# A change to a kernel

A Trainium2 kernel in Tile for eight cores. Each change is traced through the code before it is run; then its result is given, and at the end why.

## The inputs

From the reference program:

~~~python
kernel_name = 'mk_decoder_postln_d1_seqx_r2_06634d'
~~~

The reference program's inputs, by name, type and shape, before any split over the cores:

~~~text
x: bfloat16 [8, 512, 512]
ctx_2048: bfloat16 [8, 512, 1024]
mask_BxS2_fk1: bfloat16 [8, 512]
L0_attn_pos: bfloat16 [1023, 1, 512]
L0_attn_in_proj_weight: bfloat16 [1536, 512]
L0_attn_in_proj_bias: bfloat16 [1536]
L0_attn_pos_proj_weight: bfloat16 [512, 512]
L0_attn_pos_proj_bias: bfloat16 [512]
L0_attn_out_proj_weight: bfloat16 [512, 512]
L0_attn_out_proj_bias: bfloat16 [512]
L0_attn_r_w_bias: bfloat16 [16, 32]
L0_attn_r_r_bias: bfloat16 [16, 32]
L0_xattn_W_src: bfloat16 [1024, 1024]
L0_xattn_b_src: bfloat16 [1024]
L0_xattn_W_tgt: bfloat16 [512, 512]
L0_xattn_b_tgt: bfloat16 [512]
L0_xattn_W_out: bfloat16 [512, 1024]
L0_xattn_b_out: bfloat16 [512]
L0_ffn_w1: bfloat16 [2048, 512]
L0_ffn_b1: bfloat16 [2048]
L0_ffn_w2: bfloat16 [512, 2048]
L0_ffn_b2: bfloat16 [512]
~~~

## The kernel

This version passes the check below. Lines that stand in the diff are not repeated here, as marked.

~~~python
import numpy as np
import ml_dtypes
import concourse.bass as bass
from concourse import mybir
F32 = mybir.dt.float32
BF = mybir.dt.bfloat16
F16 = mybir.dt.float16
ALU = mybir.AluOpType
ACT = mybir.ActivationFunctionType
AX = mybir.AxisListType
ALL8 = ("core_a", "core_b", "hbm")
GROUPS = [list(range(8))]
def input_shard_spec():
    return {
        "x": (None, ALL8, None),
        "ctx_2048": (ALL8, None, None),
        "mask_BxS2_fk1": (ALL8, None),
        "L0_attn_pos_proj_bias": (ALL8,),
        "L0_attn_pos_proj_weight": (ALL8, None),
        "L0_attn_out_proj_weight": (ALL8, None),
        "L0_xattn_W_src": (ALL8, None),
        "L0_xattn_W_tgt": (ALL8, None),
        "L0_xattn_W_out": (ALL8, None),
        "L0_ffn_w1": (ALL8, None),
        "L0_ffn_w2": (None, ALL8),
    }
def _consts():
    bf = ml_dtypes.bfloat16
    ident = np.eye(128, dtype=np.float32).astype(bf)
    rel = np.zeros((128, 4, 4, 4, 8), np.float32)
    for hg in range(4):
        for h4 in range(4):
            for j in range(8):
                rel[hg * 32 + h4 * 8 + j, h4, hg, :, j] = 1.0
    ind = np.zeros((128, 128), np.float32)
    for q in range(128):
        ind[(q % 32) // 8, q] = 1.0
    neg = np.zeros((128, 16, 4, 8), np.float32)
    for p in range(4):
        neg[p] = -1e30
        neg[p, :, p, :] = 0.0
# ... lines 42 to 48 stand in the diff
    out = outs[0]
    c_ident, c_rest = _consts()
    d_ident = nc.inline_tensor(c_ident, name="c_ident")
    d_rest = nc.inline_tensor(c_rest, name="c_rest")
    from contextlib import ExitStack
    with ExitStack() as es:
# ... lines 55 to 66 stand in the diff
        natI = P.tile([128, 12, 512], BF, name="natI", tag="gA")
        wi = ins["L0_attn_in_proj_weight"]
        def load_i(c):
            nc.sync.dma_start(
                out=natI[:, 4 * c : 4 * c + 4, :],
                in_=wi[512 * c : 512 * c + 512, :].rearrange("(m p) e -> p m e", p=128),
            )
        for i in range(4):
            nc.scalar.dma_start(
                out=xn[:, i, :],
                in_=ins["x"][:, 16 * i : 16 * i + 16, :].rearrange("t s e -> s t e"),
            )
        load_i(0)
        brow = P.tile([64, 128], BF, name="brow")
        def bload(r0, n, src, eng=None):
            (eng or nc.sync).dma_start(out=brow[r0 : r0 + n, :], in_=src.rearrange("(c p) -> c p", p=128))
        bload(0, 8, ins["L0_attn_in_proj_bias"][0:1024], nc.scalar)
# ... lines 84 to 90 stand in the diff
        for k in range(2):
            nc.scalar.dma_start(
                out=brow[16:17, 64 * k : 64 * k + 64],
                in_=ins["L0_attn_pos_proj_bias"][:].rearrange("(o p) -> o p", o=1),
            )
        load_i(2)
        rows = P.tile([1, 4, 512], BF, name="rows")
        def rload(k, src, eng):
            eng.dma_start(out=rows[:, k, :], in_=src.rearrange("(o p) -> o p", o=1))
# ... lines 100 to 111 stand in the diff
        nc.sync.dma_start(out=natC[64:128, :], in_=ins["L0_xattn_W_tgt"][:, :])
        ctxn = P.tile([128, 4, 1024], BF, name="ctxn", tag="gC")
        nc.sync.dma_start(out=ctxn[:], in_=ins["ctx_2048"][0, :, :].rearrange("(i p) f -> p i f", p=128))
        natD = natW[:, 512:1024]
        nc.sync.dma_start(out=natD[0:64, :], in_=ins["L0_xattn_W_out"][:, 0:512])
        nc.sync.dma_start(out=natD[64:128, :], in_=ins["L0_xattn_W_out"][:, 512:1024])
        nat1 = natW[:, 1024:2048].rearrange("p (a e) -> p a e", a=2)
        nc.sync.dma_start(out=nat1, in_=ins["L0_ffn_w1"][:, :].rearrange("(a p) e -> p a e", p=128))
        nat2 = natW[:, 2048:3072].rearrange("p (d h) -> p d h", d=4)
        nc.sync.dma_start(out=nat2, in_=ins["L0_ffn_w2"][:, :].rearrange("(d p) h -> p d h", p=128))
        brow2 = P.tile([64, 128], BF, name="brow2")
        def bload2(r0, n, src):
            nc.sync.dma_start(out=brow2[r0 : r0 + n, :], in_=src.rearrange("(c p) -> c p", p=128))
        bload2(0, 4, ins["L0_xattn_b_src"][0:512])
        bload2(4, 4, ins["L0_xattn_b_tgt"][:])
        bload2(8, 16, ins["L0_ffn_b1"][:])
        bload2(24, 4, ins["mask_BxS2_fk1"][0, :])
        rload(1, ins["L0_attn_out_proj_bias"][:], nc.sync)
        rload(2, ins["L0_xattn_b_src"][512:1024], nc.sync)
        rload(3, ins["L0_xattn_b_out"][:], nc.sync)
        maskb = P.tile([128, 512], BF, name="maskb")
# ... lines 133 to 142 stand in the diff
        def evac(dst, src):
            flip[0] ^= 1
            if flip[0]:
# ... lines 146 to 156 stand in the diff
            return t
# ... lines 158 to 171 stand in the diff
        bqw = P.tile([128, 4], F32, name="bqw")
# ... lines 173 to 179 stand in the diff
        vS = P.tile([128, 4, 512], BF, name="vS", tag="t2")
        for m in range(4):
            ps = psb()
            for e in range(4):
                nc.tensor.matmul(ps[:], wI[:, e, 128 * m : 128 * m + 128], xT[:, e, :], start=(e == 0), stop=(e == 3))
            nc.scalar.activation(qT[:, m, :], ps[:], ACT.Identity, bias=bqw[:, m : m + 1])
            nc.vector.tensor_scalar(qrT[:, m, :], ps[:], bqr[:, m : m + 1], None, ALU.add)
        posT = P.tile([128, 4, 16], BF, name="posT")
        t = tp([posn[0:15, 128 * e : 128 * e + 128] for e in range(4)])
        nc.vector.tensor_copy(posT[:, :, 0:15], t[:, :, 0:15])
        sP = P.tile([128, 4, 2, 64], BF, name="sP")
        t = tp([natP[:, 128 * e : 128 * e + 128] for e in range(4)])
        nc.vector.tensor_copy(sP[:, :, 0, :], t[:, :, 0:64])
        nc.scalar.copy(sP[:, :, 1, :], t[:, :, 0:64])
        pps = PS.tile([128, 16], F32, name="pps", tag="ps")
        for e in range(4):
            nc.tensor.matmul(pps[:, 0:15], sP[:, e, :, :].rearrange("p a f -> p (a f)"), posT[:, e, 0:15], start=(e == 0), stop=(e == 3))
        pmine = P.tile([128, 16], BF, name="pmine")
# ... lines 198 to 203 stand in the diff
        sD = P.tile([128, 4, 128], BF, name="sD", tag="u3")
        s1 = P.tile([128, 4, 256], BF, name="s1", tag="u1")
        s2 = P.tile([128, 2, 512], F16, name="s2", tag="u2")
        wSrc = P.tile([128, 8, 8, 128], BF, name="wSrc", tag="gW")
        wO = P.tile([128, 8, 4, 64], BF, name="wO")
        wT = P.tile([128, 4, 8, 64], BF, name="wT")
# ... lines 210 to 215 stand in the diff
            ps = psb()
# ... lines 217 to 226 stand in the diff
        t = tp([nat1[:, a, 128 * e : 128 * e + 128] for e in range(4) for a in range(2)])
        nc.vector.tensor_copy(s1[:].rearrange("p e (a f) -> p (e a) f", a=2)[:, 0:4, :], t[:, 0:4, :])
        nc.scalar.copy(s1[:].rearrange("p e (a f) -> p (e a) f", a=2)[:, 4:8, :], t[:, 4:8, :])
        n2 = natW[:, 2048:3072]
        m2 = P.tile([128, 1024], F32, name="m2", tag="t3")
        ss2 = P.tile([128, 1024], F32, name="ss2", tag="t4")
        q2 = P.tile([128, 4, 256], F16, name="q2", tag="t5")
        nc.vector.scalar_tensor_tensor(ss2[:], n2, -1.0, n2, ALU.mult, ALU.max)
        nc.vector.tensor_scalar(m2[:], ss2[:], 1.5 * 2.0**-6, 2.0**28, ALU.max, ALU.mult)
        nc.vector.scalar_tensor_tensor(ss2[:], n2, 256.0, m2[:], ALU.mult, ALU.add)
# ... lines 237 to 243 stand in the diff
        nc.vector.tensor_copy(s2[:, 0, :], t[:, 0:4, :].rearrange("p a b -> p (a b)"))
# ... lines 245 to 255 stand in the diff
                (wD, sD, "R p e f -> S p R e f"),
                (w1, s1, "R p e f -> S p R e f"),
                (w2, s2, "R p e f -> S p R e f"),
            ]
            incs = []
            for k, (d, s, pat) in enumerate(sends):
# ... lines 262 to 335 stand in the diff
                    for j in range(4):
# ... lines 337 to 343 stand in the diff
                            tile_position=(32 * j, 32 * r),
                        )
# ... lines 346 to 352 stand in the diff
            nc.vector.bn_stats(st[:], r)
            mv = W4.tile([128, 2], F32, name="mv")
            nc.vector.bn_aggr(mv[:], st[:])
            rstd = W4.tile([128, 1], F32, name="rstd")
            ve = W4.tile([128, 1], F32, name="ve")
            nc.vector.tensor_scalar(ve[:], mv[:, 1:2], 1e-5, None, ALU.add)
            nc.gpsimd.tensor_tensor(rstd[:], ve[:], mhalf[:], ALU.pow)
            if act:
                nmr = W4.tile([128, 1], F32, name="nmr")
                nc.vector.scalar_tensor_tensor(nmr[:], mv[:, 0:1], -1.0, rstd[:], ALU.mult, ALU.mult)
                nc.scalar.activation(dst, r, ACT.Identity, bias=nmr[:], scale=rstd[:])
            else:
                nc.vector.tensor_scalar(dst, r, mv[:, 0:1], rstd[:], ALU.subtract, ALU.mult)
        sA = P.tile([128, 8, 4, 64], BF, name="sA", tag="t5")
        xA = P.tile([128, 4, 8, 64], BF, name="xA")
        for i in range(4):
            ps = psb()
            nc.tensor.matmul(ps[:], one1[:], rows[:, 1, :], start=True, stop=False, skip_group_check=True)
            for e in range(4):
                nc.tensor.matmul(
                    ps[:, 128 * e : 128 * e + 128], xT[:, e, 128 * i : 128 * i + 128], ident[:],
                    start=False, stop=False, skip_group_check=True,
# ... lines 375 to 457 stand in the diff
            nc.tensor.matmul(ps[:], one1[:], rows[:, 3, :], start=True, stop=False, skip_group_check=True)
            for e in range(4):
                x1t = xA[:, e, 2 * i : 2 * i + 2, :].rearrange("p r f -> p (r f)")
                nc.tensor.matmul(ps[:], x1t, wD[:, :, e, 0:64], start=False, stop=False, skip_group_check=True)
                nc.tensor.matmul(ps[:, 128 * e : 128 * e + 128], x1t, ident[:], start=False, stop=False, skip_group_check=True)
            for e in range(4):
                nc.tensor.matmul(ps[:], updT[:, e, 128 * i : 128 * i + 128], wD[:, :, e, 64:128], start=False, stop=(e == 3), skip_group_check=True)
            layernorm(ps[:], x2[:, i, :], act=True)
            t = tp([x2[:, i, 128 * e : 128 * e + 128] for e in range(4)])
            evac(x2T[:, :, 128 * i : 128 * i + 128], t[:])
        b1a = P.tile([128, 16], F32, name="b1a")
        nc.vector.tensor_scalar(b1a[:], bU[:, 8:24], 256.0, None, ALU.mult)
        b1b = P.tile([128, 16], F32, name="b1b")
        nc.vector.tensor_scalar(b1b[:], bU[:, 8:24], 2.0**28, None, ALU.mult)
# ... lines 472 to 490 stand in the diff
                    nc.tensor.matmul(ps[:], hq[:, c, 128 * i : 128 * i + 128], w2[:, c // 2, c % 2, :], start=(c == 0), stop=(c == 15))
                o16 = W4.tile([128, 512], F16, name="o16", tag="h0")
                nc.vector.scalar_tensor_tensor(o16[:], ps[:], 2.0**-16, b2q[:], ALU.mult, ALU.add)
                r3 = W4.tile([128, 512], F32, name="r3", tag="f0")
                nc.vector.tensor_tensor(r3[:], o16[:], x2[:, i, :], ALU.add)
                x3 = P.tile([128, 512], BF, name=f"x3_{i}", tag=f"u{i}")
                layernorm(r3[:], x3[:])
                fin = P.tile([128, 8, 512], BF, name=f"fin{i}", tag=("gA", "gB", "gC", "gD")[i])
                with tc.collective(replica_groups=GROUPS, shared_outs=[fin[:]], sems=1) as cc:
                    inc = cc.remote_dma_broadcast_einops(fin[:], x3[:], remote_sem=cc.sems[0], repeat="R p f -> S p R f")
                    cc.wait_inc(cc.sems[0], inc, acquire=[fin[:]])
                nc.sync.dma_start(out=out[:, 128 * i : 128 * i + 128, :].rearrange("r p f -> p r f"), in_=fin[:])
~~~

## The check

Each version is built for the chip and then run in the instruction-level simulator with its race detector on. The run must end, and the outputs must be finite and agree with the reference within bounds. A version can fail by a data race, a semaphore race, a deadlock, NaN or inf, wrong values, a read of memory that it has not written, or a refusal by the build. The simulator fills memory that was never written with NaN and refuses most reads of bytes that still belong to an earlier tile. Tile gives a tile its slot at its first write; tiles of one tag take their slots in the order in which the code first writes them, while other ready work may be reordered; a deadlock over slots is found when the kernel is built. The race detector takes semaphore waits and drains, with what follows from them, as order. Queue order serves between TensorE's matmuls and transposes, except in the row-tile case below; on another engine it does not order a compute instruction's write after an earlier compute instruction's read, whatever the distance. It also counts as data races, when nothing orders them, two engines on one PSUM bank and 32-partition quadrant, reads included; two matmuls from different row tiles of one tiling mode into one bank and quadrant; and two Pool instructions in which different Q7 cores both read or both write the same 16 partitions, the cores being counted from each operand's start partition. A wait on an engine's compute instruction covers its earlier compute instructions. Most reads of SBUF or PSUM bytes last written under another tensor's name are refused, padding included.

## Change 1, to the kernel above

~~~diff
--- before.py
+++ after.py
@@ -42,7 +42,11 @@
     bm = np.zeros((128, 32), np.float32)
     for h4 in range(4):
         bm[32 * h4 : 32 * h4 + 32, 8 * h4 : 8 * h4 + 8] = 1.0
-    rest = np.concatenate([ind, bm, rel.reshape(128, 512), neg.reshape(128, 512)], axis=1)
+    bo = np.zeros((128, 4, 8), np.float32)
+    for m in range(4):
+        bo[0:64, m, 2 * m] = 1.0
+        bo[64:128, m, 2 * m + 1] = 1.0
+    rest = np.concatenate([ind, bm, rel.reshape(128, 512), neg.reshape(128, 512), bo.reshape(128, 32)], axis=1)
     return ident, rest.astype(bf)
 def kernel(tc, ins, outs):
     nc = tc.nc
@@ -55,12 +59,13 @@
         P = es.enter_context(tc.sbuf_pool(name="persist", bufs=1))
         W2 = es.enter_context(tc.sbuf_pool(name="work2", bufs=2))
         W4 = es.enter_context(tc.sbuf_pool(name="work4", bufs=4))
-        PS = es.enter_context(tc.psum_pool(name="ps", bufs=4))
-        PB = es.enter_context(tc.psum_pool(name="pb", bufs=4))
+        PS = es.enter_context(tc.psum_pool(name="ps", bufs=3))
+        PB = es.enter_context(tc.psum_pool(name="pb", bufs=2))
+        PT = es.enter_context(tc.psum_pool(name="pt", bufs=1))
         def psb(name="ps"):
             return PS.tile([128, 512], F32, name=name, tag="ps")
-        def psc(name="sc"):
-            return PB.tile([128, 512], F32, name=name, tag="sc")
+        def psc(name="st", dt=F32):
+            return PB.tile([128, 2, 512], dt, name=name, tag="st")
         ident = P.tile([128, 128], BF, name="ident")
         nc.sync.dma_start(out=ident[:], in_=d_ident[:, :])
         xn = P.tile([128, 4, 512], BF, name="xn", tag="t5")
@@ -84,7 +89,7 @@
         bload(8, 4, ins["L0_attn_r_w_bias"][:, :].rearrange("h d -> (h d)"), nc.scalar)
         bload(12, 4, ins["L0_attn_r_r_bias"][:, :].rearrange("h d -> (h d)"), nc.scalar)
         load_i(1)
-        natP = P.tile([64, 512], BF, name="natP")
+        natP = P.tile([64, 512], BF, name="natP", tag="np")
         nc.sync.dma_start(out=natP[:], in_=ins["L0_attn_pos_proj_weight"][:, :])
         posn = P.tile([16, 512], BF, name="posn")
         nc.sync.dma_start(out=posn[0:15, :], in_=ins["L0_attn_pos"][0:15, :, :].rearrange("r o e -> r (o e)"))
@@ -100,12 +105,13 @@
         rload(0, ins["L0_attn_in_proj_bias"][1024:1536], nc.scalar)
         natS = P.tile([128, 1024], BF, name="natS", tag="u4")
         nc.sync.dma_start(out=natS[:], in_=ins["L0_xattn_W_src"][:, :])
-        crest = P.tile([128, 1184], BF, name="crest")
+        crest = P.tile([128, 1216], BF, name="crest")
         nc.sync.dma_start(out=crest[:], in_=d_rest[:, :])
         cind = crest[:, 0:128]
         cbm = crest[:, 128:160]
         crel = crest[:, 160:672].rearrange("p (r c) -> p r c", r=4)
         cneg = crest[:, 672:1184]
+        cbo = crest[:, 1184:1216].rearrange("p (m h) -> p m h", m=4)
         natW = P.tile([128, 3072], BF, name="natW", tag="t6")
         natC = natW[:, 0:512]
         nc.sync.dma_start(out=natC[0:64, :], in_=ins["L0_attn_out_proj_weight"][:, :])
@@ -133,10 +139,12 @@
         nc.sync.dma_start(out=maskb[:], in_=ins["mask_BxS2_fk1"][0, :].partition_broadcast(128))
         b2b = P.tile([128, 512], BF, name="b2b")
         nc.sync.dma_start(out=b2b[:], in_=ins["L0_ffn_b2"][:].partition_broadcast(128))
-        b2q = P.tile([128, 512], F16, name="b2q")
+        b2q = P.tile([128, 512], F16, name="b2q", tag="np")
         nc.gpsimd.tensor_copy(b2q[:], b2b[:])
         one1 = P.tile([1, 128], BF, name="one1")
         nc.vector.memset(one1[:], 1.0)
+        one8 = P.tile([8, 1], BF, name="one8")
+        nc.vector.memset(one8[:], 1.0)
         mhalf = P.tile([128, 1], F32, name="mhalf")
         nc.vector.memset(mhalf[:], -0.5)
         flip = [0]
@@ -146,11 +154,11 @@
                 nc.vector.tensor_copy(dst, src)
             else:
                 nc.scalar.copy(dst, src)
-        def tp(blocks, pool=None):
-            if pool is None:
-                t = PS.tile([128, len(blocks), 128], BF, name="tp", tag="ps")
+        def tp(blocks, wide=False):
+            if wide:
+                t = PB.tile([128, len(blocks), 128], BF, name="tpw", tag="st")
             else:
-                t = PB.tile([128, len(blocks), 128], BF, name="tpb", tag="sc")
+                t = PT.tile([128, len(blocks), 128], BF, name="tp", tag="tp")
             for k, b in enumerate(blocks):
                 n = b.shape[0]
                 nc.tensor.transpose(t[:, k, 0:n], b, ident[0:n, 0:n])
@@ -158,14 +166,14 @@
         wI = P.tile([128, 4, 1536], BF, name="wI", tag="gB")
         xT = P.tile([128, 4, 512], BF, name="xT")
         def in_t(m):
-            t = tp([natI[:, m, 128 * e : 128 * e + 128] for e in range(4)], PB if m % 2 else None)
+            t = tp([natI[:, m, 128 * e : 128 * e + 128] for e in range(4)], m % 3 > 0)
             evac(wI[:, :, 128 * m : 128 * m + 128], t[:])
         for i in range(4):
-            t = tp([xn[:, i, 128 * e : 128 * e + 128] for e in range(4)], PB if i % 2 else None)
+            t = tp([xn[:, i, 128 * e : 128 * e + 128] for e in range(4)], i % 3 > 0)
             evac(xT[:, :, 128 * i : 128 * i + 128], t[:])
         for m in range(4):
             in_t(m)
-        bt_ps = PS.tile([128, 17], BF, name="bt_ps", tag="ps")
+        bt_ps = PT.tile([128, 17], BF, name="bt_ps", tag="tp")
         nc.tensor.transpose(bt_ps[:, 0:17], brow[0:17, :], ident[0:17, 0:17])
         bT = P.tile([128, 17], F32, name="bT")
         nc.vector.tensor_copy(bT[:], bt_ps[:])
@@ -173,7 +181,7 @@
         nc.vector.tensor_tensor(bqw[:], bT[:, 0:4], bT[:, 8:12], ALU.add)
         bqr = P.tile([128, 4], F32, name="bqr")
         nc.vector.tensor_tensor(bqr[:], bT[:, 0:4], bT[:, 12:16], ALU.add)
-        qq = P.tile([128, 2, 4, 512], BF, name="qq")
+        qq = P.tile([128, 2, 4, 512], BF, name="qq", tag="qq")
         qT = qq[:, 0, :, :]
         qrT = qq[:, 1, :, :]
         kT = P.tile([128, 4, 512], BF, name="kT", tag="t1")
@@ -198,6 +206,9 @@
         nc.vector.memset(pmine[:], 0.0)
         nc.vector.tensor_scalar(pmine[:, 0:15], pps[:, 0:15], bT[:, 16:17], None, ALU.add)
         pall = P.tile([128, 8, 16], BF, name="pall")
+        with tc.collective(replica_groups=GROUPS, shared_outs=[pall[:]], sems=1) as cc:
+            inc = cc.remote_dma_broadcast_einops(pall[:], pmine[:], remote_sem=cc.sems[0], repeat="R p f -> S p R f")
+            cc.wait_inc(cc.sems[0], inc, acquire=[pall[:]])
         sSrc = P.tile([128, 8, 128], BF, name="sSrc", tag="u0")
         sO = P.tile([128, 4, 64], BF, name="sO")
         sT = P.tile([128, 4, 64], BF, name="sT")
@@ -210,6 +221,9 @@
         wD = P.tile([128, 8, 4, 128], BF, name="wD")
         w1 = P.tile([128, 8, 4, 256], BF, name="w1")
         w2 = P.tile([128, 8, 2, 512], F16, name="w2")
+        t = tp([natS[:, 128 * f : 128 * f + 128] for f in range(8)], True)
+        nc.vector.tensor_copy(sSrc[:, 0:4, :], t[:, 0:4, :])
+        nc.scalar.copy(sSrc[:, 4:8, :], t[:, 4:8, :])
         for m in range(4, 8):
             in_t(m)
         for m in range(4):
@@ -217,10 +231,76 @@
             for e in range(4):
                 nc.tensor.matmul(ps[:], wI[:, e, 512 + 128 * m : 512 + 128 * m + 128], xT[:, e, :], start=(e == 0), stop=(e == 3))
             nc.scalar.activation(kT[:, m, :], ps[:], ACT.Identity, bias=bT[:, 4 + m : 5 + m])
-        t = tp([natS[:, 128 * f : 128 * f + 128] for f in range(8)])
-        nc.vector.tensor_copy(sSrc[:, 0:4, :], t[:, 0:4, :])
-        nc.scalar.copy(sSrc[:, 4:8, :], t[:, 4:8, :])
-        t = tp([natC[:, 128 * f : 128 * f + 128] for f in range(4)] + [natD[:, 128 * f : 128 * f + 128] for f in range(4)])
+        psb15 = P.tile([128, 4, 15], BF, name="psb15")
+        pbd = P.tile([128, 8, 4, 4, 8], BF, name="pbd")
+        pav = pall[:].rearrange("p (g a) f -> p g a f", a=2)
+        for a in range(2):
+            nc.vector.tensor_copy(psb15[64 * a : 64 * a + 64, :, :], pav[64 * a : 64 * a + 64, :, a, 0:15])
+        for i in range(8):
+            nc.vector.tensor_tensor(
+                pbd[:, i, :, :, :],
+                psb15[:, :, 7 - i : 15 - i].unsqueeze(2).to_broadcast([128, 4, 4, 8]),
+                cbm.rearrange("p (h j) -> p h j", h=4).unsqueeze(1).to_broadcast([128, 4, 4, 8]),
+                ALU.mult,
+            )
+        hps = psb("hps")
+        hv = hps[:].rearrange("p (s t) -> p t s", t=8)
+        for hg in range(4):
+            qv = qrT[:, hg, :].rearrange("p (s t) -> p t s", t=8)
+            for i in range(8):
+                nc.tensor.matmul(
+                    hv[32 * hg : 32 * hg + 32, i, :], pbd[:, i, hg, :, :].rearrange("p h j -> p (h j)"), qv[:, i, :], start=True, stop=True
+                )
+        hsb = P.tile([128, 512], BF, name="hsb")
+        nc.vector.tensor_copy(hsb[:], hps[:])
+        ctxT = P.tile([128, 4, 512], BF, name="ctxT", tag="t3")
+        scale1 = float(1.0 / np.sqrt(32.0))
+        pT = P.tile([128, 4, 512], BF, name="pT", tag="t4")
+        for rr in range(2):
+            st = psc("sps")
+            for r in (2 * rr, 2 * rr + 1):
+                sp = st[:, r % 2, :]
+                nc.tensor.matmul(sp, cind, cneg, start=True, stop=False, skip_group_check=True)
+                for i in range(4):
+                    nc.tensor.matmul(
+                        sp[:, 128 * i : 128 * i + 128], hsb[:, 128 * i : 128 * i + 128], crel[:, r, :],
+                        start=False, stop=False, skip_group_check=True,
+                    )
+                for i in range(4):
+                    for hg in range(4):
+                        for j in range(4):
+                            tok = slice(128 * i + 32 * j, 128 * i + 32 * j + 32)
+                            co = 128 * i + 32 * hg
+                            nc.tensor.matmul(
+                                sp[32 * j : 32 * j + 32, co : co + 32],
+                                qT[32 * r : 32 * r + 32, hg, tok], kT[32 * r : 32 * r + 32, hg, tok],
+                                start=False, stop=True, skip_group_check=True,
+                                tile_position=(32 * r, 32 * j),
+                            )
+                s3 = sp.rearrange("p (g k) -> p g k", k=32)
+                mx = W2.tile([128, 16], F32, name="mx")
+                nc.vector.tensor_reduce(mx[:], s3, AX.X, ALU.max)
+                d = W4.tile([128, 16, 32], F32, name="dsub", tag="f0")
+                nc.vector.tensor_tensor(d[:], s3, mx[:].unsqueeze(2).to_broadcast([128, 16, 32]), ALU.subtract)
+                ex = W2.tile([128, 16, 32], F32, name="ex", tag="ex")
+                nc.scalar.activation(ex[:], d[:], ACT.Exp, scale=scale1)
+                sm = W2.tile([128, 16], F32, name="sm")
+                nc.vector.tensor_reduce(sm[:], ex[:], AX.X, ALU.add)
+                rs = W2.tile([128, 16], F32, name="rs")
+                nc.vector.reciprocal(rs[:], sm[:])
+                pn = W4.tile([128, 16, 32], BF, name="pn", tag="h0")
+                eng = nc.gpsimd if r < 2 else nc.vector
+                eng.tensor_tensor(pn[:], ex[:], rs[:].unsqueeze(2).to_broadcast([128, 16, 32]), ALU.mult)
+                nc.vector.transpose(pT[:, r, :], pn[:].rearrange("p g k -> p (g k)"))
+        for m in range(8, 12):
+            in_t(m)
+        for i in range(4):
+            ps = psb()
+            nc.tensor.matmul(ps[:], one1[:], rows[:, 0, :], start=True, stop=False)
+            for e in range(4):
+                nc.tensor.matmul(ps[:], xT[:, e, 128 * i : 128 * i + 128], wI[:, e, 1024:1536], start=False, stop=(e == 3))
+            evac(vS[:, i, :], ps[:])
+        t = tp([natC[:, 128 * f : 128 * f + 128] for f in range(4)] + [natD[:, 128 * f : 128 * f + 128] for f in range(4)], True)
         nc.vector.tensor_copy(sO[:], t[:, 0:4, 0:64])
         nc.vector.tensor_copy(sT[:], t[:, 0:4, 64:128])
         nc.scalar.copy(sD[:], t[:, 4:8, :])
@@ -237,7 +317,7 @@
         nc.vector.tensor_tensor(q2[:].rearrange("p d h -> p (d h)"), m2[:], ss2[:], ALU.subtract)
         ident16 = P.tile([128, 128], F16, name="ident16")
         nc.vector.tensor_copy(ident16[:], ident[:])
-        t = PS.tile([128, 8, 128], F16, name="tp2", tag="ps")
+        t = PB.tile([128, 8, 128], F16, name="tp2", tag="st")
         for a in range(2):
             for d in range(4):
                 nc.tensor.transpose(t[:, a * 4 + d, :], q2[:, d, 128 * a : 128 * a + 128], ident16[:])
@@ -245,11 +325,10 @@
         nc.scalar.copy(s2[:, 1, :], t[:, 4:8, :].rearrange("p a b -> p (a b)"))
         with tc.collective(
             replica_groups=GROUPS,
-            shared_outs=[pall[:], wSrc[:], wO[:], wT[:], wD[:], w1[:], w2[:]],
-            sems=7,
+            shared_outs=[wSrc[:], wO[:], wT[:], wD[:], w1[:], w2[:]],
+            sems=6,
         ) as cc:
             sends = [
-                (pall, pmine, "R p f -> S p R f"),
                 (wSrc, sSrc, "R p e f -> S p R e f"),
                 (wO, sO, "R p e f -> S p R e f"),
                 (wT, sT, "R p e f -> S p e R f"),
@@ -262,74 +341,47 @@
                 incs.append(cc.remote_dma_broadcast_einops(d[:], s[:], remote_sem=cc.sems[k], repeat=pat))
             for k, (d, s, pat) in enumerate(sends):
                 cc.wait_inc(cc.sems[k], incs[k], acquire=[d[:]])
-        for m in range(8, 12):
-            in_t(m)
+        bt2 = PT.tile([128, 28], BF, name="bt2", tag="tp")
+        nc.tensor.transpose(bt2[:], brow2[0:28, :], ident[0:28, 0:28])
+        bU = P.tile([128, 28], F32, name="bU")
+        nc.vector.tensor_copy(bU[:], bt2[:])
+        maskp = bU[:, 24:28]
+        cT = P.tile([128, 8, 512], BF, name="cT", tag="gD")
         for i in range(4):
-            ps = psb()
-            nc.tensor.matmul(ps[:], one1[:], rows[:, 0, :], start=True, stop=False)
-            for e in range(4):
-                nc.tensor.matmul(ps[:], xT[:, e, 128 * i : 128 * i + 128], wI[:, e, 1024:1536], start=False, stop=(e == 3))
-            evac(vS[:, i, :], ps[:])
-        psb15 = P.tile([128, 4, 15], BF, name="psb15")
-        pbd = P.tile([128, 8, 4, 4, 8], BF, name="pbd")
-        pav = pall[:].rearrange("p (g a) f -> p g a f", a=2)
-        for a in range(2):
-            nc.vector.tensor_copy(psb15[64 * a : 64 * a + 64, :, :], pav[64 * a : 64 * a + 64, :, a, 0:15])
-        for i in range(8):
-            nc.gpsimd.tensor_tensor(
-                pbd[:, i, :, :, :],
-                psb15[:, :, 7 - i : 15 - i].unsqueeze(2).to_broadcast([128, 4, 4, 8]),
-                cbm.rearrange("p (h j) -> p h j", h=4).unsqueeze(1).to_broadcast([128, 4, 4, 8]),
-                ALU.mult,
-            )
-        hps = psb("hps")
-        hv = hps[:].rearrange("p (s t) -> p t s", t=8)
-        for hg in range(4):
-            qv = qrT[:, hg, :].rearrange("p (s t) -> p t s", t=8)
-            for i in range(8):
-                nc.tensor.matmul(
-                    hv[32 * hg : 32 * hg + 32, i, :], pbd[:, i, hg, :, :].rearrange("p h j -> p (h j)"), qv[:, i, :], start=True, stop=True
-                )
-        hsb = P.tile([128, 512], BF, name="hsb")
-        nc.vector.tensor_copy(hsb[:], hps[:])
-        ctxT = P.tile([128, 4, 512], BF, name="ctxT", tag="t3")
-        scale1 = float(1.0 / np.sqrt(32.0))
-        pT = P.tile([128, 4, 512], BF, name="pT", tag="t4")
-        for r in range(4):
-            sp = psc("sps")
-            nc.tensor.matmul(sp[:], cind, cneg, start=True, stop=False, skip_group_check=True)
-            for i in range(4):
-                nc.tensor.matmul(
-                    sp[:, 128 * i : 128 * i + 128], hsb[:, 128 * i : 128 * i + 128], crel[:, r, :],
-                    start=False, stop=False, skip_group_check=True,
-                )
-            for i in range(4):
-                for hg in range(4):
-                    for j in range(4):
-                        tok = slice(128 * i + 32 * j, 128 * i + 32 * j + 32)
-                        co = 128 * i + 32 * hg
-                        nc.tensor.matmul(
-                            sp[32 * j : 32 * j + 32, co : co + 32],
-                            qT[32 * r : 32 * r + 32, hg, tok], kT[32 * r : 32 * r + 32, hg, tok],
-                            start=False, stop=True, skip_group_check=True,
-                            tile_position=(32 * r, 32 * j),
-                        )
-            s3 = sp[:].rearrange("p (g k) -> p g k", k=32)
-            mx = W2.tile([128, 16], F32, name="mx")
-            nc.vector.tensor_reduce(mx[:], s3, AX.X, ALU.max)
-            d = W4.tile([128, 16, 32], F32, name="dsub", tag="f0")
-            nc.vector.tensor_tensor(d[:], s3, mx[:].unsqueeze(2).to_broadcast([128, 16, 32]), ALU.subtract)
-            ex = W2.tile([128, 16, 32], F32, name="ex", tag="ex")
-            nc.scalar.activation(ex[:], d[:], ACT.Exp, scale=scale1)
-            sm = W2.tile([128, 16], F32, name="sm")
-            nc.vector.tensor_reduce(sm[:], ex[:], AX.X, ALU.add)
-            rs = W2.tile([128, 16], F32, name="rs")
-            nc.vector.reciprocal(rs[:], sm[:])
-            pn = W4.tile([128, 16, 32], BF, name="pn", tag="h0")
-            eng = nc.gpsimd if r < 3 else nc.vector
-            eng.tensor_tensor(pn[:], ex[:], rs[:].unsqueeze(2).to_broadcast([128, 16, 32]), ALU.mult)
-            nc.vector.transpose(pT[:, r, :], pn[:].rearrange("p g k -> p (g k)"))
-        ops = [psc("ops") for _ in range(4)]
+            t = tp([ctxn[:, i, 128 * f : 128 * f + 128] for f in range(8)])
+            nc.vector.tensor_copy(cT[:, 0:4, 128 * i : 128 * i + 128], t[:, 0:4, :])
+            nc.scalar.copy(cT[:, 4:8, 128 * i : 128 * i + 128], t[:, 4:8, :])
+        KT = P.tile([128, 4, 512], BF, name="KT", tag="KT")
+        for m in range(4):
+            ps = psb()
+            for f in range(8):
+                nc.tensor.matmul(ps[:], wSrc[:, m, f, :], cT[:, f, :], start=(f == 0), stop=(f == 7))
+            nc.vector.scalar_tensor_tensor(KT[:, m, :], ps[:], bU[:, m : m + 1], maskb[:], ALU.add, ALU.mult)
+        negm = P.tile([128, 512], BF, name="negm")
+        nc.vector.tensor_scalar(negm[:], maskb[:], 0.0, -1e30, ALU.is_equal, ALU.mult)
+        V = P.tile([128, 4, 8, 65], BF, name="V")
+        nc.vector.tensor_scalar(
+            V[:, :, :, 64], maskp.unsqueeze(2).to_broadcast([128, 4, 8]), 0.0, None, ALU.not_equal
+        )
+        def v_proj(i):
+            ps = psb()
+            nc.tensor.matmul(ps[:], one1[:], rows[:, 2, :], start=True, stop=False)
+            for f in range(8):
+                nc.tensor.matmul(ps[:], cT[:, f, 128 * i : 128 * i + 128], wSrc[:, 4:8, f, :], start=False, stop=(f == 7))
+            nc.scalar.activation(
+                V[:, i, :, 0:64], ps[:].rearrange("p (h d) -> p h d", h=8), ACT.Copy, scale=maskp[:, i : i + 1]
+            )
+        def head_norms(t, name):
+            nps = psb()
+            for m in range(4):
+                sq = W4.tile([128, 512], BF, name="sq", tag="h0")
+                nc.gpsimd.tensor_tensor(sq[:], t[:, m, :], t[:, m, :], ALU.mult)
+                nc.tensor.matmul(nps[0:8, :], cbo[:, m, :], sq[:], start=(m == 0), stop=(m == 3))
+            mxn = P.tile([8, 1], F32, name=name)
+            nc.vector.tensor_reduce(mxn[:], nps[0:8, :], AX.X, ALU.max)
+            return mxn
+        nk = head_norms(KT, "nk")
+        ops = [psc("ops") for _ in range(2)]
         for r in range(4):
             for i in range(4):
                 for hg in range(4):
@@ -337,7 +389,7 @@
                         co = 128 * i + 32 * hg
                         ho = 128 * hg + 32 * r
                         nc.tensor.matmul(
-                            ops[j][32 * r : 32 * r + 32, co : co + 32],
+                            ops[j // 2][32 * r : 32 * r + 32, j % 2, co : co + 32],
                             vS[32 * j : 32 * j + 32, i, ho : ho + 32],
                             pT[32 * j : 32 * j + 32, r, co : co + 32],
                             start=True, stop=True, skip_group_check=True,
@@ -346,7 +398,7 @@
         for j in range(4):
             evac(
                 ctxT[:].rearrange("p g (i j q) -> p j i g q", i=4, j=4)[:, j, :, :, :],
-                ops[j][:].rearrange("p (i g q) -> p i g q", i=4, g=4),
+                ops[j // 2][:, j % 2, :].rearrange("p (i g q) -> p i g q", i=4, g=4),
             )
         def layernorm(r, dst, act=False):
             st = W4.tile([128, 6], F32, name="st")
@@ -375,83 +427,107 @@
                 )
             for e in range(4):
                 nc.tensor.matmul(ps[:], ctxT[:, e, 128 * i : 128 * i + 128], wO[:, :, e, :], start=False, stop=(e == 3), skip_group_check=True)
+            if i:
+                v_proj(i - 1)
             x1 = W4.tile([128, 512], BF, name="x1", tag="h0")
             layernorm(ps[:], x1[:], act=(i % 2 == 1))
-            t = tp([x1[:, 128 * e : 128 * e + 128] for e in range(4)])
+            t = tp([x1[:, 128 * e : 128 * e + 128] for e in range(4)], True)
             evac(
                 sA[:, :, :, 16 * i : 16 * i + 16],
                 t[:].rearrange("p e (s t) -> p t e s", t=8),
             )
+        v_proj(3)
         with tc.collective(replica_groups=GROUPS, shared_outs=[xA[:]], sems=1) as cc:
             inc = cc.remote_dma_broadcast_einops(xA[:], sA[:], remote_sem=cc.sems[0], rearrange="R p S e f -> S p e R f")
             cc.wait_inc(cc.sems[0], inc, acquire=[xA[:]])
-        bt2 = PS.tile([128, 28], BF, name="bt2", tag="ps")
-        nc.tensor.transpose(bt2[:], brow2[0:28, :], ident[0:28, 0:28])
-        bU = P.tile([128, 28], F32, name="bU")
-        nc.vector.tensor_copy(bU[:], bt2[:])
-        maskp = bU[:, 24:28]
-        cT = P.tile([128, 8, 512], BF, name="cT", tag="gD")
-        for i in range(4):
-            t = tp([ctxn[:, i, 128 * f : 128 * f + 128] for f in range(8)])
-            nc.vector.tensor_copy(cT[:, 0:4, 128 * i : 128 * i + 128], t[:, 0:4, :])
-            nc.scalar.copy(cT[:, 4:8, 128 * i : 128 * i + 128], t[:, 4:8, :])
-        KT = P.tile([128, 4, 512], BF, name="KT")
-        for m in range(4):
-            ps = psb()
-            for f in range(8):
-                nc.tensor.matmul(ps[:], wSrc[:, m, f, :], cT[:, f, :], start=(f == 0), stop=(f == 7))
-            nc.vector.scalar_tensor_tensor(KT[:, m, :], ps[:], bU[:, m : m + 1], maskb[:], ALU.add, ALU.mult)
-        V = P.tile([128, 4, 512], BF, name="V")
-        for i in range(4):
-            ps = psb()
-            nc.tensor.matmul(ps[:], one1[:], rows[:, 2, :], start=True, stop=False)
-            for f in range(8):
-                nc.tensor.matmul(ps[:], cT[:, f, 128 * i : 128 * i + 128], wSrc[:, 4:8, f, :], start=False, stop=(f == 7))
-            nc.scalar.activation(V[:, i, :], ps[:], ACT.Copy, scale=maskp[:, i : i + 1])
-        negm = P.tile([128, 512], BF, name="negm")
-        nc.vector.tensor_scalar(negm[:], maskb[:], 0.0, -1e30, ALU.is_equal, ALU.mult)
         QT = P.tile([128, 4, 512], BF, name="QT", tag="t6")
         for m in range(4):
             ps = psb()
             for e in range(4):
                 nc.tensor.matmul(ps[:], wT[:, e, 2 * m : 2 * m + 2, :].rearrange("p r f -> p (r f)"), xA[:, e, :, :], start=(e == 0), stop=(e == 3))
             nc.vector.scalar_tensor_tensor(QT[:, m, :], ps[:], bU[:, 4 + m : 5 + m], maskb[:], ALU.add, ALU.mult)
+        nq = head_norms(QT, "nq")
+        okh = P.tile([8, 1], BF, name="okh")
+        pr = P.tile([8, 1], F32, name="pr")
+        nc.vector.tensor_tensor(pr[:], nq[:], nk[:], ALU.mult)
+        nc.vector.tensor_scalar(okh[:], pr[:], 230400.0, None, ALU.is_le)
+        okp = psb("okp")
+        nc.tensor.matmul(okp[0:1, 0:1], okh[:], one8[:], start=True, stop=True)
+        oki = P.tile([1, 1], mybir.dt.int32, name="oki")
+        nc.vector.tensor_copy(oki[:], okp[0:1, 0:1])
         upd = P.tile([128, 4, 512], BF, name="upd", tag="t2")
+        for half in range(2):
+            for m in range(4):
+                pts = []
+                for kk in range(2):
+                    st = psc()
+                    for k in range(2):
+                        kt = 2 * kk + k
+                        for a in range(2):
+                            hp = slice(64 * a, 64 * a + 64)
+                            nc.tensor.matmul(
+                                st[:, a, 256 * k : 256 * k + 256], KT[hp, m, 128 * kt : 128 * kt + 128],
+                                QT[hp, m, 256 * half : 256 * half + 256], start=True, stop=True, skip_group_check=True,
+                            )
+                    pt = W4.tile([128, 2, 2, 256], BF, name="pt", tag="pt")
+                    nc.scalar.activation(pt[:].rearrange("p a k q -> p a (k q)"), st[:], ACT.Exp, scale=0.125)
+                    pts.append(pt)
+                av = PS.tile([128, 2, 2, 65], F32, name="av", tag="ps")
+                first = True
+                for kt in range(4):
+                    for a in range(2):
+                        for q in range(2):
+                            nc.tensor.matmul(
+                                av[:, a, q, :], pts[kt // 2][:, a, kt % 2, 128 * q : 128 * q + 128], V[:, kt, 2 * m + a, :],
+                                start=first, stop=(kt == 3), skip_group_check=True,
+                            )
+                            first = False
+                rs = W2.tile([128, 2, 2], F32, name="rs2")
+                nc.vector.reciprocal(rs[:], av[:, :, :, 64])
+                nc.vector.tensor_tensor(
+                    upd[:, 2 * half : 2 * half + 2, 128 * m : 128 * m + 128].rearrange("p q (a d) -> p a q d", a=2),
+                    av[:, :, :, 0:64], rs[:].unsqueeze(3).to_broadcast([128, 2, 2, 64]), ALU.mult,
+                )
+        okr = nc.values_load(oki[0:1, 0:1], min_val=0, max_val=8)
+        with tc.If(okr < 8):
+            for i in range(4):
+                ups = psb("ups")
+                sums = W2.tile([128, 8], F32, name="sums")
+                for hh in range(4):
+                    ss = psc()
+                    pes = []
+                    for a in range(2):
+                        h = 2 * hh + a
+                        hp = slice(64 * a, 64 * a + 64)
+                        nc.tensor.matmul(ss[:, a, :], QT[hp, hh, 128 * i : 128 * i + 128], KT[hp, hh, :], start=True, stop=True)
+                        sm_ = W4.tile([128, 512], F32, name="smask", tag="f0")
+                        nmx = W4.tile([128, 1], F32, name="nmx")
+                        nc.vector.tensor_tensor_reduce(
+                            sm_[:], ss[:, a, :], negm[:], -0.125, 3e38, ALU.add, ALU.min, nmx[:]
+                        )
+                        pe = W4.tile([128, 512], BF, name="pe", tag="h0")
+                        nc.scalar.activation(pe[:], sm_[:], ACT.Exp, bias=nmx[:], scale=-1.0, accum_out=sums[:, h : h + 1])
+                        pes.append(pe)
+                    t = tp([pe[:, 128 * k : 128 * k + 128] for pe in pes for k in range(4)])
+                    pet = W4.tile([128, 8, 128], BF, name="pet", tag="pt")
+                    evac(pet[:], t[:])
+                    for a in range(2):
+                        h = 2 * hh + a
+                        for k in range(4):
+                            nc.tensor.matmul(
+                                ups[:, 64 * h : 64 * h + 64], pet[:, 4 * a + k, :], V[:, k, h, 0:64],
+                                start=(k == 0), stop=(k == 3), skip_group_check=True,
+                            )
+                rs = W2.tile([128, 8], F32, name="rs3")
+                nc.vector.reciprocal(rs[:], sums[:])
+                nc.vector.tensor_tensor(
+                    upd[:, i, :].rearrange("p (h d) -> p h d", h=8), ups[:].rearrange("p (h d) -> p h d", h=8),
+                    rs[:].unsqueeze(2).to_broadcast([128, 8, 64]), ALU.mult,
+                )
         updT = P.tile([128, 4, 512], BF, name="updT", tag="t1")
         x2 = P.tile([128, 4, 512], BF, name="x2", tag="t3")
         x2T = P.tile([128, 4, 512], BF, name="x2T", tag="t4")
         for i in range(4):
-            ups = psb("ups")
-            sums = W2.tile([128, 8], F32, name="sums")
-            for hh in range(4):
-                pes = []
-                for h in (2 * hh, 2 * hh + 1):
-                    hp = slice(64 * (h % 2), 64 * (h % 2) + 64)
-                    ps = psc()
-                    nc.tensor.matmul(ps[:], QT[hp, hh, 128 * i : 128 * i + 128], KT[hp, hh, :], start=True, stop=True)
-                    sm_ = W4.tile([128, 512], F32, name="smask", tag="f0")
-                    nmx = W4.tile([128, 1], F32, name="nmx")
-                    nc.vector.tensor_tensor_reduce(
-                        sm_[:], ps[:], negm[:], -0.125, 3e38, ALU.add, ALU.min, nmx[:]
-                    )
-                    pe = W4.tile([128, 512], BF, name="pe")
-                    nc.scalar.activation(pe[:], sm_[:], ACT.Exp, bias=nmx[:], scale=-1.0, accum_out=sums[:, h : h + 1])
-                    pes.append(pe)
-                t = tp([pe[:, 128 * k : 128 * k + 128] for pe in pes for k in range(4)])
-                pet = W2.tile([128, 8, 128], BF, name="pet")
-                evac(pet[:], t[:])
-                for h in (2 * hh, 2 * hh + 1):
-                    for k in range(4):
-                        nc.tensor.matmul(
-                            ups[:, 64 * h : 64 * h + 64], pet[:, 4 * (h % 2) + k, :], V[:, k, 64 * h : 64 * h + 64],
-                            start=(k == 0), stop=(k == 3), skip_group_check=True,
-                        )
-            rs = W2.tile([128, 8], F32, name="rs2")
-            nc.vector.reciprocal(rs[:], sums[:])
-            nc.vector.tensor_tensor(
-                upd[:, i, :].rearrange("p (h d) -> p h d", h=8), ups[:].rearrange("p (h d) -> p h d", h=8),
-                rs[:].unsqueeze(2).to_broadcast([128, 8, 64]), ALU.mult,
-            )
             t = tp([upd[:, i, 128 * e : 128 * e + 128] for e in range(4)])
             evac(updT[:, :, 128 * i : 128 * i + 128], t[:])
             ps = psb()
@@ -472,19 +548,25 @@
         hq = P.tile([128, 16, 512], F16, name="hq", tag="gW")
         for half in range(2):
             tk = slice(256 * half, 256 * half + 256)
-            for c2 in range(8):
-                ps = PB.tile([128, 2, 256], F32, name="f1", tag="sc")
-                ra = W4.tile([128, 2, 256], F32, name="ra", tag="f0")
-                rb = W2.tile([128, 2, 256], F32, name="rb", tag="ex")
-                for a in range(2):
-                    c = 2 * c2 + a
+            for c4 in range(4):
+                st = psc("f1")
+                ra = P.tile([128, 2, 512], F32, name=f"ra{c4}", tag=("t5", "t6")[c4 % 2])
+                rb = P.tile([128, 2, 512], F32, name=f"rb{c4}", tag=("qq", "KT")[c4 % 2])
+                for b in range(4):
+                    c = 4 * c4 + b
+                    sl = (slice(None), b // 2, slice(256 * (b % 2), 256 * (b % 2) + 256))
                     for e in range(4):
-                        nc.tensor.matmul(ps[:, a, :], w1[:, c2, e, 128 * a : 128 * a + 128], x2T[:, e, tk], start=(e == 0), stop=(e == 3))
-                    nc.scalar.activation(ra[:, a, :], ps[:, a, :], ACT.Relu, bias=b1a[:, c : c + 1], scale=256.0)
-                    nc.scalar.activation(rb[:, a, :], ps[:, a, :], ACT.Relu, bias=b1b[:, c : c + 1], scale=2.0**28)
-                sb = W4.tile([128, 2, 256], F32, name="sb", tag="f0")
-                nc.vector.scalar_tensor_tensor(sb[:], rb[:], 2.0**22, ra[:], ALU.max, ALU.add)
-                nc.vector.scalar_tensor_tensor(hq[:, 2 * c2 : 2 * c2 + 2, tk], rb[:], 2.0**22, sb[:], ALU.max, ALU.subtract)
+                        nc.tensor.matmul(
+                            st[sl], w1[:, c // 2, e, 128 * (c % 2) : 128 * (c % 2) + 128], x2T[:, e, tk],
+                            start=(e == 0), stop=(e == 3), skip_group_check=True,
+                        )
+                    nc.scalar.activation(ra[sl], st[sl], ACT.Relu, bias=b1a[:, c : c + 1], scale=256.0)
+                    nc.scalar.activation(rb[sl], st[sl], ACT.Relu, bias=b1b[:, c : c + 1], scale=2.0**28)
+                nc.vector.scalar_tensor_tensor(ra[:], rb[:], 2.0**22, ra[:], ALU.max, ALU.add)
+                nc.vector.scalar_tensor_tensor(
+                    hq[:, 4 * c4 : 4 * c4 + 4, tk], rb[:].rearrange("p a (b t) -> p (a b) t", b=2), 2.0**22,
+                    ra[:].rearrange("p a (b t) -> p (a b) t", b=2), ALU.max, ALU.subtract,
+                )
             for i in (2 * half, 2 * half + 1):
                 ps = psb()
                 for c in range(16):
~~~

### Trace

1. The hunks, in order.
 - `_consts`: adds `bo` (32 columns); `crest` grows to 1216 and gains `cbo`.
 - Pools: `PS` 3, `PB` 2 (tag "st", [128,2,512]), `PT` 1; `natP` and `b2q` share tag "np"; `one8` is new; `tp(..., wide)`.
 - `in_t`, `xn` transposes and `bt_ps` move to PB/PT; `qq` gets a tag.
 - `pall` gets its own collective; the `sSrc` transpose moves up.
 - Position term, scores, softmax, `pT`, `in_t(8..11)` and `vS` move ahead of the `natC`/`s1`/`q2` preparation.
 - `tp2` moves to tag "st"; the weight collective has six sends.
 - `bt2`, `cT`, `KT` and the tile `V` (65 columns) move before `ops`, and `head_norms` is new there; `ops` becomes two tiles of tag "st".
 - `v_proj` is interleaved with the first layernorm; cross attention loses its max subtraction and gains a guarded `tc.If` fallback.
 - FFN: four-wide `c4` groups with `ra`/`rb` on tags t5, t6, qq, KT.

2. PSUM space. `PS` holds 3 banks. `PB` tiles are 2×512×4 = 4096 B, so two slots take 4 banks. `PT` holds at most 8×128×2 = 2048 B, one bank. 3+4+1 = 8 banks, which fits exactly. `av` is 2×2×65×4 = 1040 B, within one bank.

3. Constants. Widths 128+32+512+512 = 1184, plus 32 = 1216, matching `crest[:, 1184:1216]`. For m = 0 `cbo` picks rows 0–63 for head 0 and 64–127 for head 1; for m = 3, heads 6 and 7. The four matmuls into `nps[0:8, :]` with `start=(m == 0)` fill all eight rows before the max is taken.

4. Tag "np": does `b2q` hang behind `natP`? `b2q` is written on Pool early in the code and needs the bytes of `natP`, whose last read is `tp([natP[...]...])`. That transpose needs a PT slot and `ident`, nothing from Pool and nothing from `b2q`. No cycle forms, and other ready work goes ahead.

5. Row tiles. Does one PSUM bank receive two row tiles? For scores, `sp = st[:, r % 2, :]` takes 32-row matmuls of row tile r only: r=0 in bank 0, r=1 in bank 1, then a new tile for r=2,3. For `ops[j // 2][..., j % 2, ...]` bank j takes row tile j only. For cross attention `st[:, a, ...]` takes operands at partitions 64a only. Between two TensorE writes, the Trainium skill (PSUM page) forbids different row tiles meeting in one bank, so these placements are clean in this respect.

6. `av` accumulation. `start=first` is true once per bank; that matmul clears the bits of the whole bank, and the other three (a, q) regions at kt = 0 then find clear bits and overwrite, later kt add. This is the first idiom of the PSUM page, on disjoint columns. V column 64 is the mask indicator, so masked keys (score 0, exp 1) add nothing to the sum.

7. Moved blocks and persistent tags. With P at `bufs=1`, each tag is one slot. Code order of first writes per tag is now:
 - t3: `m2` (in `tensor_scalar(m2[:], ss2[:], ...)`), later `ctxT` (its tile() call is earlier, its first write is the `evac` after `ops`), then `x2`.
 - t4: `pT`, first written by `nc.vector.transpose(pT[:, r, :], ...)` in the `rr` loop, now stands before `ss2`, first written by `nc.vector.scalar_tensor_tensor(ss2[:], n2, -1.0, n2, ...)`. In the earlier kernel `ss2` came first, with its last read ahead of the softmax.
 - t5: `xn`, `q2`, `sA`, then `ra0` and `ra2` in each half.
 So t4 has changed holders' order, and this needs following.

8. When is `pT` released? Its readers are the `ops` matmuls: `pT[32 * j : 32 * j + 32, r, co : co + 32]`, r = 0..3, and these stand after the weight collective, `cT`, `KT` and `nk`. The last is r=3, i=3, hg=3, j=3. Until it has run, `ss2` cannot have the t4 slot.

9. What waits on `ss2`? `m2` reads it, the second `ss2` write reads `m2`, `q2` is `m2 - ss2`, and the transposes `nc.tensor.transpose(t[:, a * 4 + d, :], q2[:, d, ...], ident16[:])` read `q2`. Their destination is now `t = PB.tile([128, 8, 128], F16, name="tp2", tag="st")`. Hence the first write of `tp2` cannot be issued before the last `ops` matmul.

10. Can `ops` go ahead of `tp2`? Both `ops` tiles come from `psc("ops")`, which is `PB.tile(..., tag="st")`. Order of first writes under "st" in this stretch: the two `sps` tiles, the wide tiles among `in_t(8..11)`, the `natC`/`natD` wide tile, any wide tile in between, `tp2`, then `ops[0]`, `ops[1]`. The `nat1` transpose has no `True`, so it uses PT. Tiles of one tag are first written in code order, so `ops[0]` must follow the first write of `tp2`, even with both "st" slots empty.

11. The cycle closes: `tp2` first write ← `q2` ← `ss2` in t4 ← release of `pT` ← all `ops` matmuls ← `ops` slot under "st" ← `tp2` first write. Could other work break it? Every edge is a data dependency, the single t4 slot, or the code order of one tag; reordering ready work removes none. The four `pT[:, r, :]` writes themselves need only `ex` and `rs`, so `pT` does get the slot first, as the code order of t4 demands. The old order had no such edge, since `ss2` was done before `pT`.

12. A second path joins it: `KT` needs `wSrc` from the collective that also sends `s2`, itself copied from `tp2`. That adds stalled work, without being needed for the cycle.

13. Remaining places. `pbd` on VectorE reads SBUF only, all from partition 0. The fallback's `ss`, `pet` and `ups` are written before they are read. `ra`/`rb` of c4 = 0 and 3: four quarter writes cover [2,512] before the `scalar_tensor_tensor` reads; each is 4096 B, within tags t5 (4096), t6 (6144), qq (8192), KT (4096). `okh` sums to at most 8, within `max_val=8`.

14. Weighing: the slot cycle of steps 7–11 holds on every schedule and is met while the kernel is built, before any value or race could appear. No other fault turned up. The forecast is a deadlock over t4 and "st".

Verdict before the run: it deadlocks (chance of passing: 4 in 100).

### Result

The version deadlocked.

~~~text
concourse.bass_interp.DeadlockException: Deadlock detected!
Tile ss2_812 (needed by I-814, InstTensorScalarPtr from kernel.py::314) is waiting for a slot of tag 't4' of pool 'persist' (bufs=1); all of that tag's slots are held by pT_405.
If the tiles on a line above must be live at the same time, raise bufs= for their tag or give some of them another tag.
Core 0, ins I-815, InstTensorScalarPtr from kernel.py::315 deadlocked waiting for instruction I-814, InstTensorScalarPtr from kernel.py::314 to complete in instruction I-815
Core 0, ins I-816, InstTensorScalarPtr from kernel.py::316 deadlocked waiting for instruction I-814, InstTensorScalarPtr from kernel.py::314 to complete in instruction I-816
Core 0, ins I-816, InstTensorScalarPtr from kernel.py::316 deadlocked waiting for instruction I-815, InstTensorScalarPtr from kernel.py::315 to complete in instruction I-816
Core 0, ins I-817, InstTensorTensor from kernel.py::317 deadlocked waiting for instruction I-815, InstTensorScalarPtr from kernel.py::315 to complete in instruction I-817
Core 0, ins I-817, InstTensorTensor from kernel.py::317 deadlocked waiting for instruction I-816, InstTensorScalarPtr from kernel.py::316 to complete in instruction I-817
Core 0, ins I-821, InstMatmult from kernel.py::323 deadlocked waiting for instruction I-817, InstTensorTensor from kernel.py::317 to complete in instruction I-821
Core 0, ins I-822, InstMatmult from kernel.py::323 deadlocked waiting for instruction I-817, InstTensorTensor from kernel.py::317 to complete in instruction I-822
Core 0, ins I-822, InstMatmult from kernel.py::323 deadlocked waiting for instruction I-821, InstMatmult from kernel.py::323 to start in instruction I-822
Core 0, ins I-823, InstMatmult from kernels/kernel
~~~

## Trying a fix

Steps 7 to 11 found this fault: ss2_812 of I-814 waits for t4, whose one slot pT_405 holds, and the printed part of the cut message reaches I-823. One repair is to part ss2 from pT. Tag "KT", 4096 bytes, is still unused then and costs no space.

~~~diff
--- before.py
+++ after.py
@@ -310,5 +310,5 @@
         n2 = natW[:, 2048:3072]
         m2 = P.tile([128, 1024], F32, name="m2", tag="t3")
-        ss2 = P.tile([128, 1024], F32, name="ss2", tag="t4")
+        ss2 = P.tile([128, 1024], F32, name="ss2", tag="KT")
         q2 = P.tile([128, 4, 256], F16, name="q2", tag="t5")
         nc.vector.scalar_tensor_tensor(ss2[:], n2, -1.0, n2, ALU.mult, ALU.max)
~~~

ss2 becomes the first holder of tag KT and is last read when q2 is formed. The tile KT follows it there and needs the weight collective, which already lies behind q2, so no new cycle appears. Both tiles take 4096 bytes, so no tag grows. The remaining risk is a fault that the deadlock hid: the new If with its loaded value, the norm guard, or the wide PSUM tiles. Chance of passing: 77 in 100.

The patched version passed the check.

The run confirms that `ss2` on tag "KT" breaks the cycle, in the simulator; the patched version was not run on a chip. The patch cures the fault and keeps the whole change. The first write of `KT` waits for the subtraction into `q2`. `KT` needs `wSrc`, sent from `sSrc`. A tag of its own for `ss2` would avoid that wait, if space allows.

## Why change 1 failed

Two rules of the check decide the case: tiles of one tag are first written in code order, and the pool `persist` gives each tag one slot. Before the change `ss2` stood ahead of `pT` in the code, so the first write of `pT` waited for the last read of `ss2` and nothing before `tp2` waited for `ops`. The end of the cycle at `ops` follows from the code.

On a chip. The build stops while the instructions are being ordered, so no program exists and nothing reaches a chip.

The trace in hindsight. The forecast was right, and by the real cause. Steps 7 to 11 decided it and hold. The message confirms the holder, the waiter and the chain down to the transposes; the "st" edge rests on the code. Recounted: 8 banks, 1216 columns, 1040 B for `av`, 4096 B for each of `ra`, `rb`; all hold.

Nothing in the verdict rests on step 12. Each send has its own semaphore, and a declared wait holds later accesses of the buffer in its `acquire=`. A read of `wSrc` therefore waits for the count on `cc.sems[0]`, which the sends of `sSrc` feed.

The closings of steps 5, 6 and 13 are not tested by the failing run, which stopped while the kernel was being built. The patched version keeps those lines as printed, so its pass bears on them in the simulator.

To carry over. When a block that writes a tile of a `bufs=1` tag is moved ahead of another writer of that tag, follow from the new holder's last reader back through every other tag it needs, and see whether the displaced tile stands on that path.
